# A change to a kernel

A Trainium2 kernel in raw Bass. Each change is traced through the code before it is run; then its result is given, and at the end why.

## The reference

~~~python
import numpy as np
import jax
import jax.numpy as jnp
def _softmax(x, axis=-1):
    return jax.nn.softmax(x, axis=axis)
def _gelu(x):
    return jax.nn.gelu(x, approximate=True)
def _silu(x):
    return jax.nn.silu(x)
def _sigmoid(x):
    return jax.nn.sigmoid(x)
def _layernorm(x, axis=-1, eps=1e-05):
    m = jnp.mean(x, axis=axis, keepdims=True)
    v = jnp.var(x, axis=axis, keepdims=True)
    return (x - m) / jnp.sqrt(v + eps)
def _scatter_add(tgt, idx, src, axis=0):
    return tgt.at[idx].add(src)
def _segment_sum(src, seg, n):
    return jax.ops.segment_sum(src, seg, n)
kernel_name = 'mk_cond_resid_d1_seqx_r4_6f3255'
def setup_inputs(seed: int=0):
    np.random.seed(seed)
    _w = jnp.asarray
    def _rec_inputs():
        import jax
        import jax.numpy as jnp
        _rk = jax.random.key(seed)
        x = -0.0003929 + 0.9999 * jax.random.normal(jax.random.fold_in(_rk, 1), (128, 64, 256), jnp.float32)
        _lenS = 64 - jax.random.randint(jax.random.fold_in(_rk, 7), (128,), 0, max(1, 64 // 4) + 1, jnp.int32)
        _lenS2 = 64 - jax.random.randint(jax.random.fold_in(_rk, 8), (128,), 0, max(1, 64 // 4) + 1, jnp.int32)
        itok_B_0_63 = jax.random.randint(jax.random.fold_in(_rk, 11), (128,), 0, 64, jnp.int32)
        return (x, itok_B_0_63)
    x, itok_B_0_63 = _rec_inputs()
    def _L0_cond_setup():
        import jax, jax.numpy as jnp
        import numpy as np
        NUM_CATEGORIES = 64
        INPUT_DIM = 256
        HIDDEN_DIM = 256
        B = 64
        S = 64
        key = jax.random.key(seed)
        kx, kc, kw = jax.random.split(key, 3)
        x = jax.random.normal(kx, (B, S, INPUT_DIM), dtype=jnp.float32)
        cat_ids = jax.random.randint(kc, (B,), 0, NUM_CATEGORIES, dtype=jnp.int32)
        W = 0.02 * jax.random.normal(kw, (NUM_CATEGORIES, INPUT_DIM, HIDDEN_DIM), dtype=jnp.float32)
        b = jnp.zeros((NUM_CATEGORIES, HIDDEN_DIM), dtype=jnp.float32)
        return {'x': x, 'cat_ids': cat_ids, 'W': W, 'b': b}
    _L0_cond_all = _L0_cond_setup()
    _L0_cond_in = {k: v for k, v in _L0_cond_all.items() if k in ('W', 'b')}
    del _L0_cond_all
    return {'x': x, 'itok_B_0_63': itok_B_0_63, 'L0_cond_W': _L0_cond_in['W'], 'L0_cond_b': _L0_cond_in['b']}
def reference(x, itok_B_0_63, L0_cond_W, L0_cond_b):
    import jax
    import jax.numpy as jnp
    def _L0_cond_ref(x, cat_ids, W, b):
        import jax, jax.numpy as jnp
        import numpy as np
        NUM_CATEGORIES = 64
        INPUT_DIM = 256
        HIDDEN_DIM = 256
        B = 64
        S = 64
        selected_W = W[cat_ids]
        selected_b = b[cat_ids]
        out = jnp.einsum('bsd,bdh->bsh', x, selected_W) + selected_b[:, None, :]
        return out
    x = x + _L0_cond_ref(x, itok_B_0_63, L0_cond_W, L0_cond_b)
    return x
_drawn_inputs = setup_inputs
def setup_inputs(seed=0):
    import zlib
    import numpy as np
    out = dict(_drawn_inputs(seed))
    spreads = {'L0_cond_b': (0.0, 0.1)}
    factors = {}
    for name, (base, spread) in spreads.items():
        noise = np.random.default_rng([zlib.crc32(name.encode()), seed]).standard_normal(out[name].shape)
        drawn = base * np.exp(spread * noise) if base else spread * noise
        out[name] = jnp.asarray(drawn.astype(out[name].dtype))
    for name, factor in factors.items():
        out[name] = (out[name] * factor).astype(out[name].dtype)
    return out
~~~

## The kernel

This version passes the check below. Lines that stand in the diff are not repeated here, as marked.

~~~python
from contextlib import ExitStack
import concourse.bass as bass
from concourse import mybir
ALU = mybir.AluOpType
AX_X = mybir.AxisListType.X
F32 = mybir.dt.float32
I32 = mybir.dt.int32
P = 128
GROUP = 8
# ... lines 10 to 27 stand in the diff
    K = D // P
    HALF = P // PAIR
# ... lines 30 to 39 stand in the diff
    with ExitStack() as ctx:
        def sb(name, shape, dt=F32):
            return ctx.enter_context(nc.sbuf_tensor(name, shape, dt))
        def sem(name):
            return ctx.enter_context(nc.semaphore(name))
        w_all = sb("w_all", [P, C, K, H])
        w_slot = sb("w_slot", [P, WEIGHT_SLOTS, K, H])
        x_nat = sb("x_nat", [P, X_SLOTS, ROWS, D])
        xT = sb("xT", [P, XT_SLOTS, K, GROUP, S])
        xbT = sb("xbT", [P, XT_SLOTS, K, GROUP, S])
        out_sb = sb("out_sb", [P, OUT_SLOTS, PAIR, H])
        ident = sb("ident", [P, P])
        zeros = sb("zeros", [P, P])
        iota_free = sb("iota_free", [P, P])
# ... lines 54 to 61 stand in the diff
        cat_row_i = sb("cat_row_i", [P, B], I32)
        cat_col_i = sb("cat_col_i", [P, 1], I32)
        cat_col = sb("cat_col", [P, 1])
        key_row = sb("key_row", [P, B])
        key_col = sb("key_col", [P, 1])
        smaller = sb("smaller", [P, B])
        rank = sb("rank", [P, 1])
        at_position = sb("at_position", [P, B])
        in_category = sb("in_category", [P, C])
        place_of_partition = sb("place_of_partition", [P, GROUP, SPREAD])
        place_fraction = sb("place_fraction", [P, GROUP, SPREAD])
        group_starts = sb("group_starts", [P, GROUPS])
        started = sb("started", [P, GROUPS - 1])
        group_of = sb("group_of", [P, 1])
        rank_in_groups = sb("rank_in_groups", [P, 1])
        which_group = sb("which_group", [P, GROUPS])
        place_in_pair = sb("place_in_pair", [P, PAIR])
        which_pair = sb("which_pair", [P, PAIRS])
        x_place = sb("x_place", [P, GROUP, SPREAD])
        out_row_of = sb("out_row_of", [P, PAIR, HALF])
        x_index = sb("x_index", [P, GROUPS], I32)
        out_index = sb("out_index", [P, PAIRS], I32)
# ... lines 84 to 90 stand in the diff
        xt_ps = [[ctx.enter_context(nc.psum_tensor(f"xt_ps{g}{k}", [P, ROWS, GROUP, SPREAD], F32))
                  for k in range(K)] for g in range(XT_SLOTS)]
        mm_ps = [ctx.enter_context(nc.psum_tensor(f"mm_ps{r}", [P, PAIR, H], F32))
                 for r in range(BANKS)]
        last_pairs_ps = [ps for n in range(GROUP // QUAD) for ps in (
            mm_ps[(QUADS - GROUP // QUAD + n) % BANKS][:, 0, :],
            xt_ps[GROUPS % XT_SLOTS][n][:, :, :, :].rearrange("p r j a -> p (r j a)")[:, 0:H])]
# ... lines 98 to 104 stand in the diff
        cats_loaded = sem("cats_loaded")
        bias_loaded = sem("bias_loaded")
        const_step = sem("const_step")
        consts_ready = sem("consts_ready")
        plan_step = sem("plan_step")
        plan_products = sem("plan_products")
        plan_read = sem("plan_read")
        w_loaded = [sem(f"w_loaded{n}") for n in range(LOADS_IN_FLIGHT)]
        w_loads_done = sem("w_loads_done")
        x_loaded = [sem(f"x_loaded{n}") for n in range(X_SLOTS)]
        halves_transposed = sem("halves_transposed")
        xT_ready = sem("xT_ready")
        xbT_ready = sem("xbT_ready")
        even_weights_ready = sem("even_weights_ready")
        odd_weights_ready = sem("odd_weights_ready")
# ... lines 120 to 177 stand in the diff
                      allow_small_or_imprecise_dtypes=True).then_inc(consts_ready, 1)
            pool.iota(iota_part[:, :], [[0, 1]], base=0, channel_multiplier=1,
                      allow_small_or_imprecise_dtypes=True).then_inc(consts_ready, 1)
            pool.iota(iota_part_i[:, :], [[0, 1]], base=0, channel_multiplier=1).then_inc(consts_ready, 1)
            pool.iota(place_of_partition[:, :, :], [[1, GROUP], [0, SPREAD]], base=0, channel_multiplier=0,
                      allow_small_or_imprecise_dtypes=True).then_inc(consts_ready, 1)
            pool.iota(group_starts[:, :], [[GROUP, GROUPS]], base=0, channel_multiplier=0,
                      allow_small_or_imprecise_dtypes=True).then_inc(consts_ready, 1)
            pool.memset(ones[:, :], 1.0).then_inc(consts_ready, 1)
            pool.memset(zeros[:, :], 0.0).then_inc(const_step, 1)
            pool.wait_ge(const_step, 1)
            pool.affine_select(out=ident[:, :], in_=zeros[:, :], compare_op=ALU.not_equal, fill=1.0, base=0,
                               pattern=[[-1, P]], channel_multiplier=1).then_inc(consts_ready, 1)
            def gather(g):
                if g >= X_SLOTS:
                    pool.wait_ge(halves_transposed, K * (g - X_SLOTS + 1))
                pool.indirect_dma_start(
                    x_nat[:, g % X_SLOTS, :, :].rearrange("p r d -> p (r d)"), None, x_rows,
# ... lines 196 to 259 stand in the diff
            def step(instruction):
                steps[0] += 1
                instruction.then_inc(plan_step, 1)
                dve.wait_ge(plan_step, steps[0])
            V = nc.vector
# ... lines 265 to 281 stand in the diff
            V.scalar_tensor_tensor(out=key_row[:, :], in0=cat_row_i[:, :], scalar=float(B), in1=iota_free[:, :],
                                   op0=ALU.mult, op1=ALU.add).then_inc(plan_step, 1)
            steps[0] += 1
            step(V.scalar_tensor_tensor(out=key_col[:, :], in0=cat_col_i[:, :], scalar=float(B),
                                        in1=iota_part[:, :], op0=ALU.mult, op1=ALU.add))
            step(V.tensor_scalar(smaller[:, :], key_row[:, :], key_col[:, 0:1], 0.0, ALU.is_lt, ALU.add,
                                 accum_out=rank[:, 0:1]))
            V.tensor_scalar(started[:, :], group_starts[:, 1:GROUPS], rank[:, 0:1], 0.0, ALU.is_le, ALU.add,
                            accum_out=group_of[:, 0:1]).then_inc(plan_step, 1)
            V.tensor_scalar(rank_in_groups[:, :], rank[:, :], 1.0 / GROUP, None, ALU.mult
                            ).then_inc(plan_step, 1)
            steps[0] += 2
            dve.wait_ge(plan_step, steps[0])
            V.tensor_scalar(x_place[:, :, :], place_fraction[:, :, :], group_of[:, 0:1],
                            rank_in_groups[:, 0:1], ALU.add, ALU.is_equal).then_inc(plan_step, 1)
            V.tensor_scalar(which_group[:, :], iota_free[:, 0:GROUPS], group_of[:, 0:1], x_row0[:, 0:1],
                            ALU.is_equal, ALU.mult).then_inc(plan_step, 1)
            steps[0] += 2
            X_PLAN = steps[0]
            step(V.tensor_scalar(at_position[:, :], iota_free[:, :], rank[:, 0:1], None, ALU.is_equal))
            V.tensor_scalar(in_category[:, :], iota_free[:, 0:C], cat_col[:, 0:1], None, ALU.is_equal
                            ).then_inc(plan_step, 1)
            V.tensor_reduce(place_in_pair[:, :], at_position[:, :].rearrange("p (t j) -> p j t", j=PAIR),
                            AX_X, ALU.add).then_inc(plan_step, 1)
            steps[0] += 2
            step(V.tensor_reduce(which_pair[:, :], at_position[:, :].rearrange("p (t j) -> p t j", j=PAIR),
                                 AX_X, ALU.add))
            assert (X_PLAN, steps[0]) == (PLAN_STEPS["x"], PLAN_STEPS["categories"])
            dve.wait_ge(plan_products, 1)
            V.tensor_scalar(x_index[:, :], x_index_ps, row_in_spread[:, 0:1], None, ALU.add
                            ).then_inc(plan_read, 1)
            step(V.tensor_scalar(out_row_of[:, :, :],
# ... lines 314 to 385 stand in the diff
            def warm_up(times):
                for _ in range(times):
                    T.transpose(xt_ps[1][0][:, 0, :, :].rearrange("p j a -> p (j a)"), ident[:, :], ident[:, :])
            pe.wait_ge(plan_step, PLAN_STEPS["x"])
            T.matmul(x_index_ps, x_place[:, :, :].rearrange("p j a -> p (j a)"), which_group[:, :],
                     start=True, stop=True).then_inc(plan_products, 1)
            pe.wait_ge(plan_step, PLAN_STEPS["categories"])
            pe.wait_ge(consts_ready, 7)
# ... lines 394 to 401 stand in the diff
            pe.wait_ge(plan_step, PLAN_STEPS["out"])
            pe.wait_ge(plan_read, 1)
            T.matmul(out_index_ps, out_row_of[:, :, :].rearrange("p j a -> p (j a)"), which_pair[:, :],
                     start=True, stop=True).then_inc(plan_products, 1)
            warm_up(WARM_UP[0])
            pe.wait_ge(plan_step, PLAN_STEPS["sorted"])
            pe.wait_ge(bias_loaded, 16)
            for k in range(K):
                last = T.matmul(bias_ps[:, k, :], bias_nat[:, k * P:(k + 1) * P], sorted_in_category[:, :],
                                start=True, stop=True)
            last.then_inc(plan_products, 1)
            def transpose_half(x_slot, slot, k):
                for r in range(ROWS):
# ... lines 415 to 438 stand in the diff
                        to = sums(quad, p)
# ... lines 440 to 446 stand in the diff
                    to = sums(pair // PAIR, pair % PAIR)
                    pe.wait_ge(even_weights_ready, t + 1)
                    pe.wait_ge(odd_weights_ready, t + 1)
                    for k in range(K):
# ... lines 451 to 471 stand in the diff
    import concourse.bacc as bacc
    from concourse.bass_utils import run_bass_kernel_spmd
    nc = bacc.Bacc("TRN2", target_bir_lowering=False, num_devices=1)
    arrays, args = {}, []
    for name in _INS:
        a = np.ascontiguousarray(inputs[name])
        arrays[f"in_{name}"] = a
        args.append(nc.dram_tensor(f"in_{name}", a.shape, mybir.dt.from_np(a.dtype), kind="ExternalInput").ap())
    shape = inputs["x"].shape
    out = nc.dram_tensor("out", shape, mybir.dt.float32, kind="ExternalOutput").ap()
    build_cond_residual(nc, *args, out)
    result = run_bass_kernel_spmd(nc, [arrays], core_ids=[0])
    return result.results[0]["out"]
~~~

## The check

Each version is built for the chip and then run in the instruction-level simulator with its race detector on. The run must end, and the outputs must be finite and agree with the reference within bounds. A version can fail by a data race, a semaphore race, a deadlock, NaN or inf, wrong values, a read of memory that it has not written, or a refusal by the build. The simulator fills memory that was never written with NaN and refuses most reads of bytes that still belong to an earlier tile.

## Change 1, to the kernel above

~~~diff
--- before.py
+++ after.py
@@ -10,18 +10,15 @@
 QUAD = 4
 PAIR = 2
 X_SLOTS = 4
-X_AHEAD = 3
 XT_SLOTS = 2
 BANKS = 4
 WEIGHT_SLOTS = 8
 OUT_SLOTS = 4
-GROUPS_PER_BLOCK = X_SLOTS
-QUADS_PER_BLOCK = GROUPS_PER_BLOCK * GROUP // QUAD
-LOADS_IN_FLIGHT = 4
-UNCHECKED_LOADS = 6
+LOADS_IN_FLIGHT = 8
+UNCHECKED_LOADS = 12
+FLAGS_AT_ONCE = 13
 WARM_UP = (3, 5)
-SHARED_FROM, SHARED_TO = 4, 1
-PLAN_STEPS = {"x": 15, "categories": 19, "out": 20, "sorted": 21}
+PLAN_STEPS = {"x": 17, "categories": 21, "out": 22, "sorted": 24}
 def build_cond_residual(nc, x, cat, weights, bias, out):
     B, S, D = x.shape
     C, _, H = weights.shape
@@ -30,10 +27,10 @@
     SPREAD = P // GROUP
     ROWS = S // SPREAD
     QUADS = B // QUAD
-    BLOCKS = QUADS // QUADS_PER_BLOCK
     GROUPS = B // GROUP
     PAIRS = B // PAIR
-    assert GROUPS_PER_BLOCK == X_SLOTS and B == P and S == HALF and D == H == 2 * P and SPREAD * ROWS == S
+    assert B == P and S == HALF and D == H == 2 * P and SPREAD * ROWS == S
+    assert WEIGHT_SLOTS == GROUP and C % LOADS_IN_FLIGHT == 0 and (C - UNCHECKED_LOADS) % FLAGS_AT_ONCE == 0
     x_rows = x.rearrange("b (a r) d -> (b a) (r d)", r=ROWS)
     out_rows = out.rearrange("b s h -> (b s) h")
     weight_loads = weights.rearrange("c (k p) h -> c p k h", p=P)
@@ -54,8 +51,11 @@
         iota_part = sb("iota_part", [P, 1])
         iota_part_i = sb("iota_part_i", [P, 1], I32)
         spread_i = sb("spread_i", [P, 1], I32)
-        half_i = sb("half_i", [P, 1], I32)
+        fourth_i = sb("fourth_i", [P, 1], I32)
+        low_i = sb("low_i", [P, 1], I32)
         row_in_spread = sb("row_in_spread", [P, 1])
+        fourth = sb("fourth", [P, 1])
+        low = sb("low", [P, 1])
         row_in_half = sb("row_in_half", [P, 1])
         x_row0 = sb("x_row0", [P, 1])
         out_row0 = sb("out_row0", [P, 1])
@@ -84,7 +84,6 @@
         cat_sorted = sb("cat_sorted", [1, B], I32)
         samples_of = sb("samples_of", [1, C], I32)
         ones = sb("ones", [P, 1])
-        sample_sorted = sb("sample_sorted", [1, B], I32)
         sorted_in_category = sb("sorted_in_category", [C, B])
         bias_nat = sb("bias_nat", [C, H])
         bias_sorted = sb("bias_sorted", [P, K, B])
@@ -98,7 +97,6 @@
         x_index_ps = mm_ps[0][:, 0, 0:GROUPS]
         out_index_ps = mm_ps[0][:, 1, 0:PAIRS]
         cat_sorted_ps = mm_ps[1][0:1, 0, 0:B]
-        sample_sorted_ps = mm_ps[1][0:1, 1, 0:B]
         samples_of_ps = mm_ps[2][0:1, 1, 0:C]
         sorted_ps = mm_ps[2][0:C, 0, 0:B]
         bias_ps = mm_ps[3][:, 0, :].rearrange("p (k b) -> p k b", k=K)
@@ -120,58 +118,39 @@
         pairs_done = sem("pairs_done")
         quads_copied = sem("quads_copied")
         stored = [sem(f"stored{n}") for n in range(OUT_SLOTS)]
-        odd_stored = sem("odd_stored")
-        shared = range(QUADS - SHARED_FROM, QUADS - SHARED_TO)
-        assert len(shared) < OUT_SLOTS and SHARED_FROM <= OUT_SLOTS
         last_group = QUADS - GROUP // QUAD
         def copies_until(q, p):
             return q + 1 if q < last_group else last_group + PAIR * (q - last_group) + p + 1
-        def scatters_until(q):
-            in_slot = range(q % OUT_SLOTS, q + 1, OUT_SLOTS)
-            return sum(1 if n in shared else PAIR for n in in_slot)
+        def values(engine, table):
+            tile, most = table
+            return nc.values_load_multi_w_load_instructions(tile, engines=[engine], min_val=0, max_val=most)[1]
         block = ctx.enter_context(nc.Block())
         @block.sync
         def _(sp):
             sp.dma_start(cat_row_i[:, :], cat.partition_broadcast(P)).then_inc(cats_loaded, 16)
             sp.dma_start(cat_col_i[:, :], cat.rearrange("(b a) -> b a", a=1)).then_inc(cats_loaded, 16)
-            def load(c, slot, **when):
-                sp.dma_start(w_all[:, bass.ds(c, 1), :, :].rearrange("p c k h -> p (c k) h"),
-                             weight_loads[bass.ds(c, 1)].rearrange("c p k h -> p (c k) h"), **when
-                             ).then_inc(w_loaded[slot], 16)
-            def loaded(turn, slot):
-                sp.wait_ge(w_loaded[slot], 16 * (turn + 1))
+            def load(c, **when):
+                sp.dma_start(w_all[:, c, :, :], weight_loads[c], **when
+                             ).then_inc(w_loaded[c % LOADS_IN_FLIGHT], 16)
+            for c in range(LOADS_IN_FLIGHT):
+                load(c)
+                if c == 0:
+                    sp.dma_start(bias_nat[:, :], bias).then_inc(bias_loaded, 16)
+            samples = {}
+            for c in range(C):
+                sp.wait_ge(w_loaded[c % LOADS_IN_FLIGHT], 16 * (c // LOADS_IN_FLIGHT + 1))
                 sp.sem_inc(w_loads_done, 1)
-            for slot in range(LOADS_IN_FLIGHT):
-                load(slot, slot)
-                if slot == 0:
-                    sp.dma_start(bias_nat[:, :], bias).then_inc(bias_loaded, 16)
-            for slot in range(UNCHECKED_LOADS - LOADS_IN_FLIGHT):
-                loaded(0, slot)
-                load(LOADS_IN_FLIGHT + slot, slot)
-            def load_if_needed(turn, slot):
-                c = turn * LOADS_IN_FLIGHT + slot
-                samples = sp.value_load(samples_of[0:1, bass.ds(c, 1)], min_val=0, max_val=B)
-                loaded(turn - 1, slot)
-                load(c, slot, cond=samples > 0)
-            sp.wait_ge(plan_read, 2)
-            for slot in range(UNCHECKED_LOADS - LOADS_IN_FLIGHT, LOADS_IN_FLIGHT):
-                load_if_needed(1, slot)
-            with sp.Fori(2, C // LOADS_IN_FLIGHT) as turn:
-                for slot in range(LOADS_IN_FLIGHT):
-                    load_if_needed(turn, slot)
-            for slot in range(LOADS_IN_FLIGHT):
-                loaded(C // LOADS_IN_FLIGHT - 1, slot)
-            sp.wait_ge(plan_read, 5)
-            for q in shared:
-                t = PAIR * q + 1
-                samples = [sp.value_load(sample_sorted[0:1, PAIR * t + half:PAIR * t + half + 1],
-                                         min_val=0, max_val=B - 1) for half in range(PAIR)]
-                sp.wait_ge(quads_copied, copies_until(q, 1))
-                for half in range(PAIR):
-                    sp.dma_start(out[bass.ds(samples[half], 1), :, :].rearrange("b s h -> (b s) h"),
-                                 out_sb[HALF * half:HALF * (half + 1), q % OUT_SLOTS, 1, :]
-                                 ).then_inc(odd_stored, 16)
-            sp.wait_ge(odd_stored, 16 * PAIR * len(shared))
+                new = c + LOADS_IN_FLIGHT
+                if new < UNCHECKED_LOADS:
+                    load(new)
+                elif new < C:
+                    if new == UNCHECKED_LOADS:
+                        sp.wait_ge(plan_read, 2)
+                    if (new - UNCHECKED_LOADS) % FLAGS_AT_ONCE == 0:
+                        table = samples_of[0:1, new:new + FLAGS_AT_ONCE]
+                        samples = dict(zip(range(new, new + FLAGS_AT_ONCE),
+                                           values(mybir.EngineType.SP, (table, B))))
+                    load(new, cond=samples[new] > 0)
         @block.gpsimd
         def _(pool):
             pool.iota(iota_free[:, :], [[1, P]], base=0, channel_multiplier=0,
@@ -196,64 +175,51 @@
                     bass.IndirectOffsetOnAxis(ap=x_index[:, g:g + 1], axis=0)
                 ).then_inc(x_loaded[g % X_SLOTS], 16)
             def scatter(q):
-                for p in range(1 if q in shared else PAIR):
+                for p in range(PAIR):
                     t = PAIR * q + p
                     pool.wait_ge(quads_copied, copies_until(q, p))
                     pool.indirect_dma_start(
                         out_rows, bass.IndirectOffsetOnAxis(ap=out_index[:, t:t + 1], axis=0),
                         out_sb[:, q % OUT_SLOTS, p, :], None).then_inc(stored[q % OUT_SLOTS], 16)
             pool.wait_ge(plan_read, 1)
-            for g in range(X_AHEAD):
+            for g in range(X_SLOTS):
                 gather(g)
             pool.wait_ge(plan_read, 3)
             for q in range(QUADS):
-                g = q * QUAD // GROUP + X_AHEAD
+                g = q * QUAD // GROUP + X_SLOTS
                 if q * QUAD % GROUP == 0 and g < GROUPS:
                     gather(g)
-                if q >= 1:
-                    scatter(q - 1)
-            scatter(QUADS - 1)
+                scatter(q)
             for q in range(QUADS - OUT_SLOTS, QUADS):
-                pool.wait_ge(stored[q % OUT_SLOTS], 16 * scatters_until(q))
-        def copy_weights(eng, copy, t, r, p, half, ready):
-            j = PAIR * t + half
-            slot = (QUAD * ((r + 1) % QUADS_PER_BLOCK) + PAIR * p + half) % WEIGHT_SLOTS
-            c = eng.value_load(cat_sorted[0:1, bass.ds(j, 1)], min_val=0, max_val=C - 1)
+                pool.wait_ge(stored[q % OUT_SLOTS], 16 * PAIR * (q // OUT_SLOTS + 1))
+        def categories(engine, g, half):
+            return values(engine, (cat_sorted[0:1, GROUP * g + half:GROUP * (g + 1):PAIR], C - 1))
+        def copy_weights(eng, copy, c, g, p, half, ready):
+            if g >= 1:
+                eng.wait_ge(pairs_done, GROUP // PAIR * (g - 1) + p + 1)
             eng.wait_ge(w_loads_done, c + 1)
-            copy(w_slot[:, slot, :, :].rearrange("p k h -> p (k h)"),
+            copy(w_slot[:, PAIR * p + half, :, :].rearrange("p k h -> p (k h)"),
                  w_all[:, bass.ds(c, 1), :, :].rearrange("p c k h -> p (c k h)")).then_inc(ready, 1)
         @block.scalar
         def _(act):
-            def x_half(g, slot, k):
+            def x_half(g, k):
+                if g >= XT_SLOTS:
+                    act.wait_ge(pairs_done, GROUP // PAIR * (g - XT_SLOTS + 1))
                 act.wait_ge(halves_transposed, K * g + k + 1)
-                nc.scalar.copy(xT[:, slot, k].rearrange("p j (a r) -> p r j a", r=ROWS),
-                               xt_ps[slot][k][:, :, :, :]).then_inc(xT_ready, 1)
-            def quad(it, r):
-                q, g, k = QUADS_PER_BLOCK * it + r, GROUPS_PER_BLOCK * it + r // K, r % K
-                static = isinstance(it, int)
-                if not static or g + 1 < GROUPS:
-                    if not static or g >= 1:
-                        act.wait_ge(pairs_done, GROUP // PAIR * g)
-                    x_half(g + 1, (r // K + 1) % XT_SLOTS, k)
-                if not static or q + 1 < QUADS:
-                    weights_of_next(it, r, q)
-            def weights_of_next(it, r, q):
-                for p in range(PAIR):
-                    t = PAIR * (q + 1) + p
-                    if not isinstance(it, int) or t >= WEIGHT_SLOTS // PAIR:
-                        act.wait_ge(pairs_done, t - WEIGHT_SLOTS // PAIR + 1)
-                    copy_weights(act, nc.scalar.copy, t, r, p, 1, odd_weights_ready)
+                slot = g % XT_SLOTS
+                nc.scalar.copy(xT[:, slot, k].rearrange("p j (r a) -> p j r a", r=ROWS),
+                               xt_ps[slot][k][:, :, :, :].rearrange("p r j a -> p j r a")).then_inc(xT_ready, 1)
+            def weights(g):
+                for p, c in enumerate(categories(mybir.EngineType.Activation, g, 1)):
+                    copy_weights(act, nc.scalar.copy, c, g, p, 1, odd_weights_ready)
             for k in range(K):
-                x_half(0, 0, k)
-            act.wait_ge(plan_read, 5)
-            weights_of_next(0, QUADS_PER_BLOCK - 1, -1)
-            for r in range(QUADS_PER_BLOCK):
-                quad(0, r)
-            with act.Fori(1, BLOCKS - 1) as it:
-                for r in range(QUADS_PER_BLOCK):
-                    quad(it, r)
-            for r in range(QUADS_PER_BLOCK):
-                quad(BLOCKS - 1, r)
+                x_half(0, k)
+            act.wait_ge(plan_read, 4)
+            weights(0)
+            for g in range(1, GROUPS):
+                for k in range(K):
+                    x_half(g, k)
+                weights(g)
         @block.vector
         def _(dve):
             steps = [0]
@@ -265,17 +231,20 @@
             dve.wait_ge(consts_ready, 5)
             V.tensor_single_scalar(spread_i[:, :], iota_part_i[:, :], SPREAD - 1, ALU.bitwise_and
                                    ).then_inc(plan_step, 1)
-            V.tensor_single_scalar(half_i[:, :], iota_part_i[:, :], HALF - 1, ALU.bitwise_and
-                                   ).then_inc(plan_step, 1)
+            V.tensor_scalar(fourth_i[:, :], iota_part_i[:, :], SPREAD.bit_length() - 1, ROWS - 1,
+                            ALU.logical_shift_right, ALU.bitwise_and).then_inc(plan_step, 1)
+            V.tensor_scalar(low_i[:, :], iota_part_i[:, :], SPREAD - 1, ROWS.bit_length() - 1,
+                            ALU.bitwise_and, ALU.logical_shift_left).then_inc(plan_step, 1)
             V.tensor_scalar(place_fraction[:, :, :], place_of_partition[:, :, :], 1.0 / GROUP, None, ALU.mult
                             ).then_inc(plan_step, 1)
             V.tensor_scalar(x_row0[:, :], iota_part[:, :], float(SPREAD), None, ALU.mult).then_inc(plan_step, 1)
             V.tensor_scalar(out_row0[:, :], iota_part[:, :], float(S), None, ALU.mult).then_inc(plan_step, 1)
-            steps[0] += 5
+            steps[0] += 6
             dve.wait_ge(plan_step, steps[0])
             V.tensor_copy(row_in_spread[:, :], spread_i[:, :]).then_inc(plan_step, 1)
-            V.tensor_copy(row_in_half[:, :], half_i[:, :]).then_inc(plan_step, 1)
-            steps[0] += 2
+            V.tensor_copy(fourth[:, :], fourth_i[:, :]).then_inc(plan_step, 1)
+            V.tensor_copy(low[:, :], low_i[:, :]).then_inc(plan_step, 1)
+            steps[0] += 3
             dve.wait_ge(cats_loaded, 32)
             V.tensor_copy(cat_col[:, :], cat_col_i[:, :]).then_inc(plan_step, 1)
             steps[0] += 1
@@ -314,72 +283,57 @@
                                  place_in_pair[:, :].unsqueeze(2).broadcast_to([P, PAIR, HALF]),
                                  out_row0[:, 0:1], None, ALU.mult))
             assert steps[0] == PLAN_STEPS["out"]
-            dve.wait_ge(plan_products, 5)
+            V.tensor_tensor(row_in_half[:, :], fourth[:, :], low[:, :], ALU.add).then_inc(plan_step, 1)
+            steps[0] += 1
+            assert steps[0] == PLAN_STEPS["sorted"] - 1
+            dve.wait_ge(plan_products, 4)
             V.tensor_copy(samples_of[:, :], samples_of_ps).then_inc(plan_read, 1)
             step(V.tensor_copy(sorted_in_category[:, :], sorted_ps))
             assert steps[0] == PLAN_STEPS["sorted"]
-            dve.wait_ge(plan_products, 6)
+            dve.wait_ge(plan_products, 5)
             V.tensor_scalar(out_index[:, :], out_index_ps, row_in_half[:, 0:1], None, ALU.add
                             ).then_inc(plan_read, 1)
-            V.tensor_copy(sample_sorted[:, :], sample_sorted_ps).then_inc(plan_read, 1)
             V.tensor_copy(cat_sorted[:, :], cat_sorted_ps).then_inc(plan_read, 1)
-            dve.wait_ge(plan_products, 7)
+            dve.wait_ge(plan_products, 6)
             V.tensor_copy(bias_sorted[:, :, :], bias_ps).then_inc(plan_read, 1)
-            def xb_half(g, slot, k):
+            def xb_half(g, k):
                 dve.wait_ge(xT_ready, K * g + k + 1)
+                slot = g % XT_SLOTS
                 V.tensor_tensor(
-                    xbT[:, slot, k].rearrange("p j (a r) -> p r j a", r=ROWS), xt_ps[slot][k][:, :, :, :],
-                    bias_sorted[:, k, bass.ds(GROUP * g, GROUP)].unsqueeze(1).unsqueeze(3).broadcast_to(
-                        [P, ROWS, GROUP, SPREAD]), ALU.add).then_inc(xbT_ready, 1)
-            def copy_out(slot, q):
+                    xbT[:, slot, k].rearrange("p j (r a) -> p j r a", r=ROWS),
+                    xt_ps[slot][k][:, :, :, :].rearrange("p r j a -> p j r a"),
+                    bias_sorted[:, k, GROUP * g:GROUP * (g + 1)].unsqueeze(2).unsqueeze(3).broadcast_to(
+                        [P, GROUP, ROWS, SPREAD]), ALU.add).then_inc(xbT_ready, 1)
+            def slot_is_free(q):
+                if q >= OUT_SLOTS:
+                    dve.wait_ge(stored[q % OUT_SLOTS], 16 * PAIR * (q // OUT_SLOTS))
+            def copy_out(q):
+                slot_is_free(q)
                 dve.wait_ge(pairs_done, PAIR * (q + 1))
-                V.tensor_copy(out_sb[:, slot, :, :], mm_ps[slot][:, :, :]).then_inc(quads_copied, 1)
-            def slot_is_free(q):
-                dve.wait_ge(stored[q % OUT_SLOTS], 16 * scatters_until(q - OUT_SLOTS))
+                V.tensor_copy(out_sb[:, q % OUT_SLOTS, :, :], mm_ps[q % BANKS][:, :, :]).then_inc(quads_copied, 1)
             def copy_out_pairs(q):
+                slot_is_free(q)
                 for p in range(PAIR):
                     t = PAIR * q + p
                     dve.wait_ge(pairs_done, t + 1)
                     V.tensor_copy(out_sb[:, q % OUT_SLOTS, p, :], last_pairs_ps[t - PAIRS + GROUP // PAIR]
                                   ).then_inc(quads_copied, 1)
-            def quad(it, r):
-                q, g, k = QUADS_PER_BLOCK * it + r, GROUPS_PER_BLOCK * it + r // K, r % K
-                static = isinstance(it, int)
-                if not static or g + 1 < GROUPS:
-                    if not static or g >= 1:
-                        dve.wait_ge(pairs_done, GROUP // PAIR * g)
-                    xb_half(g + 1, (r // K + 1) % XT_SLOTS, k)
-                if not static or q + 1 < QUADS:
-                    weights_of_next(it, r, q)
-                if not static or q >= 1:
-                    turn = QUADS_PER_BLOCK // OUT_SLOTS * it + (r - 1) // OUT_SLOTS
-                    if not static:
-                        dve.wait_ge(stored[(r - 1) % OUT_SLOTS], 16 * PAIR * turn)
-                    elif turn >= 1:
-                        slot_is_free(q - 1)
-                    if not static or q - 1 < QUADS - GROUP // QUAD:
-                        copy_out((r - 1) % OUT_SLOTS, q - 1)
-                    else:
-                        copy_out_pairs(q - 1)
-            def weights_of_next(it, r, q):
-                for p in range(PAIR):
-                    t = PAIR * (q + 1) + p
-                    if not isinstance(it, int) or t >= WEIGHT_SLOTS // PAIR:
-                        dve.wait_ge(pairs_done, t - WEIGHT_SLOTS // PAIR + 1)
-                    copy_weights(dve, V.tensor_copy, t, r, p, 0, even_weights_ready)
-            dve.wait_ge(plan_read, 6)
+            dve.wait_ge(plan_read, 5)
             for k in range(K):
-                xb_half(0, 0, k)
-            weights_of_next(0, QUADS_PER_BLOCK - 1, -1)
-            for r in range(QUADS_PER_BLOCK):
-                quad(0, r)
-            with dve.Fori(1, BLOCKS - 1) as it:
-                for r in range(QUADS_PER_BLOCK):
-                    quad(it, r)
-            for r in range(QUADS_PER_BLOCK):
-                quad(BLOCKS - 1, r)
-            slot_is_free(QUADS - 1)
-            copy_out_pairs(QUADS - 1)
+                xb_half(0, k)
+            cs = categories(mybir.EngineType.DVE, 0, 0)
+            for p in range(GROUP // PAIR):
+                copy_weights(dve, V.tensor_copy, cs[p], 0, p, 0, even_weights_ready)
+            for g in range(GROUPS - 1):
+                for k in range(K):
+                    xb_half(g + 1, k)
+                cs = categories(mybir.EngineType.DVE, g + 1, 0)
+                for n in range(PAIR):
+                    for p in range(PAIR * n, PAIR * n + PAIR):
+                        copy_weights(dve, V.tensor_copy, cs[p], g + 1, p, 0, even_weights_ready)
+                    copy_out(PAIR * g + n)
+            for n in range(PAIR):
+                copy_out_pairs(QUADS - PAIR + n)
         @block.tensor
         def _(pe):
             T = nc.tensor
@@ -394,8 +348,6 @@
             T.matmul(samples_of_ps, ones[:, :], in_category[:, :], start=True, stop=True
                      ).then_inc(plan_products, 1)
             T.matmul(cat_sorted_ps, cat_col[:, :], at_position[:, :], start=True, stop=True
-                     ).then_inc(plan_products, 1)
-            T.matmul(sample_sorted_ps, iota_part[:, :], at_position[:, :], start=True, stop=True
                      ).then_inc(plan_products, 1)
             T.matmul(sorted_ps, in_category[:, :], at_position[:, :], start=True, stop=True
                      ).then_inc(plan_products, 1)
@@ -415,24 +367,22 @@
                     last = T.transpose(xt_ps[slot][k][:, r, :, :].rearrange("p j a -> p (j a)"),
                                        x_nat[:, x_slot, r, k * P:(k + 1) * P], ident[:, :])
                 last.then_inc(halves_transposed, 1)
-            def group(it, r):
-                g = GROUPS_PER_BLOCK * it + r
-                static = isinstance(it, int)
+            def group(g):
                 def sums(quad, p):
-                    if static and g == GROUPS - 1:
+                    if g == GROUPS - 1:
                         return last_pairs_ps[PAIR * quad + p]
-                    return mm_ps[(GROUP // QUAD * r + quad) % BANKS][:, p, :]
-                x_slot, slot, next_slot = (r + 1) % X_SLOTS, r % XT_SLOTS, (r + 1) % XT_SLOTS
-                if not static or g + 1 < GROUPS:
-                    pe.wait_ge(x_loaded[x_slot], 16 * (it + (r + 1) // X_SLOTS + 1))
+                    return mm_ps[(GROUP // QUAD * g + quad) % BANKS][:, p, :]
+                slot = g % XT_SLOTS
+                if g + 1 < GROUPS:
+                    pe.wait_ge(x_loaded[(g + 1) % X_SLOTS], 16 * ((g + 1) // X_SLOTS + 1))
                     for k in range(K):
-                        if not static or g + 1 >= XT_SLOTS:
+                        if g + 1 >= XT_SLOTS:
                             pe.wait_ge(xbT_ready, K * (g + 1 - XT_SLOTS) + k + 1)
-                        transpose_half(x_slot, next_slot, k)
+                        transpose_half((g + 1) % X_SLOTS, (g + 1) % XT_SLOTS, k)
                 pe.wait_ge(xbT_ready, K * g + K)
                 for quad in range(GROUP // QUAD):
                     q = GROUP // QUAD * g + quad
-                    if not static or q >= BANKS:
+                    if q >= BANKS:
                         pe.wait_ge(quads_copied, q - BANKS + 1)
                     for p in range(PAIR):
                         j = QUAD * quad + PAIR * p
@@ -440,7 +390,7 @@
                         for k in range(K):
                             T.matmul(to[:, k * P:(k + 1) * P],
                                      xbT[:, slot, k, j:j + PAIR, :].rearrange("p j s -> p (j s)"), ident[:, :],
-                                     start=(k == 0 and (p == 0 or (static and g == GROUPS - 1))), stop=False, is_transpose=True,
+                                     start=(k == 0 and (p == 0 or g == GROUPS - 1)), stop=False, is_transpose=True,
                                      skip_group_check=True)
                 for pair in range(GROUP // PAIR):
                     t = GROUP // PAIR * g + pair
@@ -451,21 +401,16 @@
                         for half in range(PAIR):
                             j = PAIR * pair + half
                             last = T.matmul(to[HALF * half:HALF * (half + 1), :],
-                                            xT[:, slot, k, j, :], w_slot[:, (GROUP * r + j) % WEIGHT_SLOTS, k, :],
+                                            xT[:, slot, k, j, :], w_slot[:, j, k, :],
                                             start=False, stop=(k == K - 1), skip_group_check=True)
                     last.then_inc(pairs_done, 1)
             warm_up(WARM_UP[1])
             pe.wait_ge(x_loaded[0], 16)
             for k in range(K):
                 transpose_half(0, 0, k)
-            pe.wait_ge(plan_read, 6)
-            for r in range(GROUPS_PER_BLOCK):
-                group(0, r)
-            with pe.Fori(1, BLOCKS - 1) as it:
-                for r in range(GROUPS_PER_BLOCK):
-                    group(it, r)
-            for r in range(GROUPS_PER_BLOCK):
-                group(BLOCKS - 1, r)
+            pe.wait_ge(plan_read, 5)
+            for g in range(GROUPS):
+                group(g)
 _INS = ["x", "itok_B_0_63", "L0_cond_W", "L0_cond_b"]
 def kernel(**inputs):
     import numpy as np
~~~

### Trace

1. Hunks in order, with GROUPS=16, QUADS=32, PAIRS=64, K=2, SPREAD=16, ROWS=4.
 - Constants: LOADS_IN_FLIGHT 8, UNCHECKED_LOADS 12, FLAGS_AT_ONCE 13; PLAN_STEPS 17/21/22/24; block constants and shared-quad constants go.
 - Buffers: `half_i` becomes `fourth_i`, `low_i`, `fourth`, `low`; `sample_sorted` and its PSUM view in mm_ps[1] go.
 - Helpers: `odd_stored`, `shared`, `scatters_until` go; `values` loads several registers.
 - SP: 64 loads unrolled, eight semaphores, flags read 13 at a time; direct stores go.
 - Pool: four gathers ahead, every pair scattered indirectly.
 - Act and DVE: unrolled groups; x halves written in order (r a); DVE loses its own `pairs_done` wait before `xb_half`.
 - DVE plan: two new shift/mask ops, an add, renumbered waits.
 - PE: one plan matmul fewer, groups unrolled, weight slot `j`.

2. Asserts and plan_step. 64 % 8 = 0 and (64-12) % 13 = 0. The plan opens with 6 increments, then 3, then cat_col: 10. key_row 11, key_col 12, rank 13, started/rank_in_groups 15, x_place/which_group 17 = "x". at_position 18, in_category/place_in_pair 20, which_pair 21. out_row_of 22, row_in_half 23, sorted_in_category 24. Both asserts hold, including `PLAN_STEPS["sorted"] - 1`. PE's wait for 22 cannot be met by the add, since `step` waits for 22 before the add is issued.

3. New plan operands. `fourth_i` is (p>>4)&3, as SPREAD.bit_length()-1 = 4; `low_i` is (p&15)<<2. Both ops of each instruction are bit operations on int32, which the Trainium skill's page on DVE scalar operands calls exact in raw-bit mode. The wait for 6 precedes the copies into `fourth` and `low`; `key_col`'s step waits for 12, past those copies, so the later add reads landed data. `row_in_half` is read by out_index after step 24 has been waited for. Closed.

4. plan_products and plan_read. Products: x_index 1, samples_of 2, cat_sorted 3, sorted 4, out_index 5, bias 6; DVE waits 1, 4, 5, 6. Reads: x_index 1, samples_of 2, out_index 3, cat_sorted 4, bias_sorted 5. SP waits 2, Pool 1 and 3, Act 4, DVE and PE 5. For SP, Pool, Act and DVE, each names the tile it uses. The out_index matmul reuses mm_ps[0] only after `pe.wait_ge(plan_read, 1)`. While DVE reads mm_ps[2], PE writes bank mm_ps[0], then warm-up in xt_ps[1][0]. No shared bank.

5. Does the new row order still give the right output? x row (b,a) holds s = 4a+r. The transposes place it at xt_ps[r, j, a]; Act and DVE now write column r*16+a. Both xT and xbT use that order, so sum partition c carries s = 4*(c&15)+(c>>4). `row_in_half` is exactly low + fourth, and masking by 3 removes the half bit for partitions 64 to 127. The scatter index is sample*64 + s. Since every pair now goes through `out_index`, no direct store needs the old order. Closed.

6. Access patterns. `xt_ps` read as p j r a has strides 16, 128, 1; output merges r and a; the bias view becomes [P,8,4,16] with strides 1,0,0. That is three free dims, no more than the former r j a form, whose output had three unmergeable strides. One PSUM input on DVE, as required.

7. SP. Loads 0..7 start; at c=0 the wait is w_loaded[0] ≥ 16, then load 8; c=3 issues 11; c=4 has new=12, waits plan_read 2 and reads flags 12..24. Further tables start at 25, 38, 51; the last is 51..63, and c=55 issues 63. One load per semaphore is in flight. c=63 waits w_loaded[7] ≥ 128. plan_read 2 depends on categories alone, so no cycle with weights. A skipped load must still raise its semaphore; the removed loop relied on the same `cond=` form with a following `loaded`, so the passing code shows that it does. `w_loads_done` rises in category order, and consumers wait c+1.

8. Multi-value loads. `cat_sorted[0:1, 8g+half:8g+8:2]` gives four values: half 1, g=15 gives 121, 123, 125, 127. Act reads after plan_read 4, DVE after 5. How the helper handles the step of 2, and its register count for 13 values, is not printed; nothing printed makes either illegal.

9. Weight slots. Copy for group g pair p goes to slot 2p+half after pairs_done ≥ 4(g-1)+p+1; PE reads slot `j` = 2*pair+half. The readers of g-1 pair p are finished. even/odd_weights_ready reach t+1 in t order. Sound.

10. DVE's missing wait: can `xb_half(g)` overwrite xbT still read by group g-2? It waits xT_ready K*g+k+1; Act produced that only after `pairs_done` ≥ 4*(g-1), which is group g-2 finished. For g=2 that is 4. The ordering passes through Act. xt_ps reuse: PE's transposes of g+1 wait xbT_ready for g-1, which itself follows Act's read. Closed.

11. Progress at group 1. PE transposes group 2 after xbT of group 0, then needs xbT_ready 4 and weights(1). Act does x_half(1), whose halves PE wrote in group(0), then weights(1) behind pairs 0..3. x_half(2) wants pairs_done 4 only. DVE: xb_half(1), weights with pairs_done 1 and 2, copy_out(0) at 2, weights 3 and 4, copy_out(1) at 4. No cycle. Middle, g=7: PE's quads_copied waits are 11 and 12; DVE has copied quads to 13 by the end of its trip 6. Met.

12. Pool. gather(4) at q=0 waits halves_transposed 2, done before group(0). At q=2g' the gather waits for group g' transposed, while DVE can already copy to quad 2g'+3 with scatters to 2g'-1. PE therefore gets past that transpose. Last gather is 15 at q=22. `stored` for quad q waits 32*(q//4), full multiples with both scatters of all earlier uses; final waits are 256. Sound.

13. Last group. q=30, 31 wait quads_copied 27 and 28, so mm_ps[2] and [3] are free; xt_ps[0][n] is free because xbT_ready 32 covers group 14. Pair copies raise quads_copied to 31..34, equal to copies_until(30,0) through (31,1). The four pairs lie in four separate banks, so DVE reads one while PE fills another.

14. Leftovers: every removed name's printed uses go with it; SBUF growth is a few bytes less than the sample row removed.

15. Weighing: no fault emerges. The riskiest new access is DVE's xbT write without its own pairs_done wait, closed by `act.wait_ge(pairs_done, GROUP // PAIR * (g - XT_SLOTS + 1))` before the xT_ready increment. The remaining doubt is the unprinted multi-value load with a stepped slice. The forecast is a pass.

Verdict before the run: it passes the check (chance of passing: 86 in 100).

### Result

The version passed the check. It also gave the right result on a Trainium2 chip.

## Why change 1 passed

A near version failed with a data race:

~~~text
RaceCondition: Single-core race (core 0)
WRITE(sorted_in_category) without proper synchronization with prior op READ(sorted_in_category) which is PE instruction #10, but this WRITE is only synchronized with PE instructions through #4.
Prior Instruction I-4270 :  PE Matmult out=[dt.float32@mm_ps3_set+128:[[512, 128], [1, 128]]] in=[dt.float32@sorted_in_category_set:[[128, 64], [1, 128]], dt.float32@bias_nat_set+128:[[256, 64], [1, 128]]] start_tensor_calc=True stop_tensor_calc=True tile_size=(64, 128) tile_position=(0, 0)  update:S[plan_products]++1
[cut]
~~~

From that version to this one:

~~~diff
--- before.py
+++ after.py
@@ -19,5 +19,5 @@
 FLAGS_AT_ONCE = 13
 WARM_UP = (3, 5)
-PLAN_STEPS = {"x": 17, "categories": 21, "out": 22, "sorted": 23}
+PLAN_STEPS = {"x": 17, "categories": 21, "out": 22, "sorted": 24}
 def build_cond_residual(nc, x, cat, weights, bias, out):
     B, S, D = x.shape
@@ -286,9 +286,9 @@
             V.tensor_tensor(row_in_half[:, :], fourth[:, :], low[:, :], ALU.add).then_inc(plan_step, 1)
             steps[0] += 1
-            assert steps[0] == PLAN_STEPS["sorted"] - 0
+            assert steps[0] == PLAN_STEPS["sorted"] - 1
             dve.wait_ge(plan_products, 4)
             V.tensor_copy(samples_of[:, :], samples_of_ps).then_inc(plan_read, 1)
             step(V.tensor_copy(sorted_in_category[:, :], sorted_ps))
-            assert steps[0] == PLAN_STEPS["sorted"] + 1
+            assert steps[0] == PLAN_STEPS["sorted"]
             dve.wait_ge(plan_products, 5)
             V.tensor_scalar(out_index[:, :], out_index_ps, row_in_half[:, 0:1], None, ALU.add
~~~

The easiest place to break is the renumbered plan count. The change puts `V.tensor_tensor(row_in_half[:, :], ...)` between `out_row_of` (22) and the copy into `sorted_in_category`, so the add is increment 23 and the copy is 24. PE reads `sorted_in_category` in the bias matmuls after `pe.wait_ge(plan_step, PLAN_STEPS["sorted"])`. With `"sorted": 24` only the copy's own increment can complete that count, so the read follows the write.

The near version had `"sorted": 23`, with the asserts bent to `- 0` and `+ 1`, so the build still accepted it. The add alone then released PE. The message names this pair: PE instruction #10 reads `sorted_in_category` with `update:S[plan_products]++1`, while the WRITE is ordered only after PE #4. That fits the code: x_index, samples_of, cat_sorted and sorted are PE #1 to #4, which `dve.wait_ge(plan_products, 4)` covers; out_index is #5, the three `WARM_UP[0]` transposes #6 to #8, the bias matmuls #9 and #10.

The deciding rule is from the code and the message: a counting wait must reach an increment that shows the write of the tile complete, here the increment of the instruction that writes `sorted_in_category`. The kernel before the change used 21, counted without the add and the extra shift and copy.

The trace in hindsight. The forecast was right. Step 2 decided it by counting "row_in_half 23, sorted_in_category 24", though it named only PE's wait for 22 and never tied 24 to the bias matmuls that read the tile.

Step 6 is false in "whose output had three unmergeable strides": the former r, j, a output had strides 1, 64 and 4, and 64 = 16 × 4, so j and a merge and two remain. Step 14 is false in "a few bytes less than the sample row removed": the four new columns less `half_i` add 12 bytes of data a partition, against 512 removed.

Step 8 left the helper's stepped slice and 13-value load open; the simulator and chip results settle both for this kernel.

To carry over. When an instruction with its own increment is inserted into a counted plan, recount up to each consumer's wait and check that the number is no lower than the increment of the instruction writing the tile, since an assert edited alongside the table proves nothing.
